# A change to a kernel

A Trainium2 kernel in raw Bass. Each change is traced through the code before it is run; then its result is given, and at the end why.

## The inputs

The reference program's inputs, by name, type and shape:

~~~text
r_dense: float32 [2048, 13]
r_sparse_idx: int32 [2048, 26]
L0_rec_emb_tables: float32 [26, 12500, 64]
L0_rec_dw1: float32 [13, 64]
L0_rec_db1: float32 [64]
L0_rec_dw2: float32 [64, 64]
L0_rec_db2: float32 [64]
L0_rec_ow1: float32 [2079, 512]
L0_rec_ob1: float32 [512]
L0_rec_ow2: float32 [512, 256]
L0_rec_ob2: float32 [256]
L0_rec_ow3: float32 [256, 128]
L0_rec_ob3: float32 [128]
L0_rec_ow4: float32 [128, 1]
L0_rec_ob4: float32 [1]
~~~

## The kernel

This version passes the check below. Lines that stand in the diff are not repeated here, as marked.

~~~python
from contextlib import ExitStack
import numpy as np
import concourse.bass as bass
from concourse import mybir
F32 = mybir.dt.float32
I32 = mybir.dt.int32
U32 = mybir.dt.uint32
# ... lines 8 to 16 stand in the diff
    idx: bass.AP,
    first: bass.AP,
    table: bass.AP,
    dw1: bass.AP,
    dw2: bass.AP,
    ow1: bass.AP,
    ow1_pairs: bass.AP,
    ow2: bass.AP,
    ow3: bass.AP,
    ow4: bass.AP,
    biases: bass.AP,
    ident: bass.AP,
    out: bass.AP,
    V: int,
):
# ... lines 32 to 51 stand in the diff
        def psum(name, shape):
            return ctx.enter_context(nc.psum_tensor(name, shape, F32))
# ... lines 54 to 73 stand in the diff
        dw1_sb = sb("dw1_sb", [ND, D])
        dw2_sb = sb("dw2_sb", [D, D])
        w1_sb = sb("w1_sb", [P, NP, H1])
        w1d_sb = sb("w1d_sb", [D, H1])
        w1p_sb = sb("w1p_sb", [PR, PC, H1])
# ... lines 79 to 136 stand in the diff
            sp.dma_start(ident_sb[:], ident).then_inc(ident_in, 16)
            for n, (a, b) in enumerate(GROUPS):
                sp.dma_start(w1_sb[:, a:b, :], w1_dram[:, a:b, :]).then_inc(w1_in[n], 16)
            sp.dma_start(w1d_sb[:], ow1[0:D, :]).then_inc(w1x_in, 16)
            sp.dma_start(w1p_sb[:], ow1_pairs.rearrange("(c r) n -> r c n", r=PR)).then_inc(w1x_in, 16)
# ... lines 142 to 171 stand in the diff
                else:
# ... lines 173 to 244 stand in the diff
            act.dma_start(bias_sb[:], biases).then_inc(dense_w_in, 16)
            act.dma_start(dense_sb[:], dense_t).then_inc(dense_w_in, 16)
            act.dma_start(dw1_sb[:], dw1).then_inc(dense_w_in, 16)
            act.dma_start(dw2_sb[:], dw2).then_inc(dense_w_in, 16)
            act.wait_ge(dense_w_in, 4 * 16)
            for c in range(B // CHUNK):
                cols = slice(c * CHUNK, (c + 1) * CHUNK)
                act.wait_ge(dense1_done, c + 1)
                nc.scalar.activation(dense_h[:, cols], gram_ps[0:D, c, :], ACT.Relu,
                                     bias=bias_sb[0:D, DB1:DB1 + 1]).then_inc(dense_h_ready, 1)
            for c in range(B // CHUNK):
                cols = slice(c * CHUNK, (c + 1) * CHUNK)
                act.wait_ge(dense2_done, c + 1)
# ... lines 258 to 312 stand in the diff
            for c in range(B // CHUNK):
                nc.tensor.matmul(gram_ps[0:D, c, :], dw1_sb[:], dense_sb[:, c * CHUNK:(c + 1) * CHUNK],
                                 start=True, stop=True).then_inc(dense1_done, 1)
            for c in range(B // CHUNK):
                pe.wait_ge(dense_h_ready, c + 1)
# ... lines 318 to 471 stand in the diff
    for f in range(n):
        for g in range(f + 1, n):
            number[f, g] = len(number)
    order = []
    for s in range(slots):
        for d in range(1, deltas + 1):
            f, g = emb_of_slot[s], emb_of_slot[(s + d) % slots]
            order.append(number[min(f, g), max(f, g)])
    return order
def kernel(**inputs):
    import numpy as _np
    import concourse.bacc as _bacc
    from concourse import mybir as _mybir
    from concourse.bass_utils import run_bass_kernel_spmd as _run
    x = {k.removeprefix("L0_rec_"): _np.asarray(v) for k, v in inputs.items()}
# ... lines 487 to 504 stand in the diff
        "first_dram": _np.stack([base, idx[:, 0]], axis=1),
        "table_dram": x["emb_tables"].reshape(NF * V, D),
        "dw1_dram": x["dw1"],
        "dw2_dram": x["dw2"],
        "ow1_dram": x["ow1"],
        "ow1_pairs_dram": ow1_pairs,
        "ow2_dram": x["ow2"],
        "ow3_dram": x["ow3"],
        "ow4_dram": x["ow4"],
        "biases_dram": biases,
        "ident_dram": _np.eye(P, dtype=_np.float32),
    }
    arrays = {k: _np.ascontiguousarray(v) for k, v in arrays.items()}
    nc = _bacc.Bacc("TRN2", target_bir_lowering=False, num_devices=1)
    args = [nc.dram_tensor(k, a.shape, _mybir.dt.from_np(a.dtype), kind="ExternalInput").ap()
            for k, a in arrays.items()]
    args.append(nc.dram_tensor("out_dram", (B, 1), F32, kind="ExternalOutput").ap())
    kernel_body(nc, *args, V)
    r = _run(nc, [arrays], core_ids=[0])
    return r.results[0]["out_dram"]
~~~

## The check

Each version is built for the chip and then run in the instruction-level simulator with its race detector on. The run must end, and the outputs must be finite and agree with the reference within bounds. A version can fail by a data race, a semaphore race, a deadlock, NaN or inf, wrong values, a read of memory that it has not written, or a refusal by the build. The simulator fills memory that was never written with NaN and refuses most reads of bytes that still belong to an earlier tile.

## Change 1, to the kernel above

~~~diff
--- before.py
+++ after.py
@@ -8,9 +8,8 @@
 ALU = mybir.AluOpType
 ACT = mybir.ActivationFunctionType
 P = 128
-TILES = 2
-GRAM_PARTS = 8
 GROUPS = [(0, 4), (4, 8), (8, 12), (12, 13)]
+BATCH = 4
 def kernel_body(
     nc: bass.Bass,
     dense_t: bass.AP,
@@ -32,20 +31,25 @@
     ND, B = dense_t.shape
     D = dw1.shape[1]
     H1, H2, H3 = ow1.shape[1], ow2.shape[1], ow3.shape[1]
-    N = TILES * P
-    MACROS = B // N
-    NF = idx.shape[2] // TILES
+    TILES = B // P
+    NF = idx.shape[2]
     NP = NF // 2
     SLOTS = NF + 1
     NDELTA = (SLOTS - 1) // 2
+    NPAIR = SLOTS * NDELTA
     QUAD = 32
     PC = 3
-    PR = SLOTS // PC * NDELTA
+    PR = ow1_pairs.shape[0] // PC
     M1, M2 = H1 // P, H2 // P
     CHUNK = 512
-    COLS = TILES * NF
-    BANK_OUTS = [(0, 1), (2, 3)]
-    assert SLOTS % PC == 0 and PR <= P and 2 * D == P and H3 == P and GROUPS[-1][1] == NP
+    RING = 4
+    NG = len(GROUPS)
+    N = BATCH * P
+    BATCHES = TILES // BATCH
+    SETS = P // QUAD
+    HALF = QUAD // 2
+    GCOLS = SETS * SLOTS
+    assert PR * PC >= NPAIR + 1 and PR <= P and 2 * D == P and H3 == P and H1 == CHUNK and GROUPS[-1][1] == NP
     with ExitStack() as ctx:
         def sb(name, shape, dt=F32):
             return ctx.enter_context(nc.sbuf_tensor(name, shape, dt))
@@ -54,20 +58,21 @@
         def sem(name):
             return ctx.enter_context(nc.semaphore(name))
         tr_ps = psum("tr_ps", [P, 2, CHUNK])
-        l1_ps = psum("l1_ps", [P, 2, CHUNK])
-        gram_ps = psum("gram_ps", [P, 2 * TILES, CHUNK])
-        SMALL = 2
-        idx_raw = sb("idx_raw", [P, MACROS, COLS], I32)
-        first_sb = sb("first_sb", [P, 2, COLS], I32)
-        wrap = sb("wrap", [P, MACROS, COLS])
-        idx_f = sb("idx_f", [P, MACROS, COLS])
-        all_rows = sb("all_rows", [P, (MACROS + 1) * COLS], U32)
+        gram_ps = psum("gram_ps", [P, SETS, CHUNK])
+        l1_ps = psum("l1_ps", [P, CHUNK])
+        top_ps = psum("top_ps", [P, CHUNK])
+        first_sb = sb("first_sb", [P, 2, NF], I32)
+        idx_raw = sb("idx_raw", [P, TILES, NF], I32)
+        wrap = sb("wrap", [P, TILES, NF])
+        idx_f = sb("idx_f", [P, TILES, NF])
         rows = sb("rows", [P, TILES, NF], U32)
-        emb = sb("emb", [P, TILES, NP, 2 * D])
-        feat = sb("feat", [P, QUAD, N])
-        gram_b = sb("gram_b", [P, TILES, SLOTS + NDELTA, QUAD])
-        pairs_b = sb("pairs_b", [P, TILES, SLOTS, NDELTA])
-        pairs = sb("pairs", [PR, PC, N])
+        emb = sb("emb", [P, RING, NP, 2 * D])
+        feat = [sb(f"feat{i}", [P, NP, P]) for i in range(2)]
+        slots = [sb(f"slots{i}", [D, QUAD, SETS, QUAD]) for i in range(2)]
+        gram_c = sb("gram_c", [P, QUAD, SLOTS])
+        gram_b = sb("gram_b", [P, SLOTS + NDELTA, QUAD])
+        pairs_b = sb("pairs_b", [P, PC * PR])
+        pairs = sb("pairs", [PR, PC, P])
         dense_sb = sb("dense_sb", [ND, B])
         dense_h = sb("dense_h", [D, B])
         dense_e = sb("dense_e", [D, B])
@@ -79,58 +84,58 @@
         w2_sb = sb("w2_sb", [P, M1, H2])
         w3_sb = sb("w3_sb", [P, M2, H3])
         w4_sb = sb("w4_sb", [P, 1])
-        bias_sb = sb("bias_sb", [P, 10])
+        bias_sb = sb("bias_sb", [P, 6])
         ident_sb = sb("ident_sb", [P, P])
-        h1 = sb("h1", [P, M1, N])
+        h1 = sb("h1", [P, H1])
+        h1t = [sb(f"h1t{i}", [P, M1, N]) for i in range(2)]
         h2 = sb("h2", [P, M2, N])
         h3 = sb("h3", [P, N])
         y = sb("y", [1, B])
-        OB1, OB2, OB3 = 0, M1, M1 + M2
-        DB1, DB2, OB4 = OB3 + 1, OB3 + 2, OB3 + 3
+        OB2, OB3, DB1, DB2, OB4 = 0, M2, M2 + 1, M2 + 2, M2 + 3
         first_in = sem("first_in")
         idx_in = sem("idx_in")
-        gather_turn = sem("gather_turn")
-        gram_turn = sem("gram_turn")
         dense_w_in = sem("dense_w_in")
         ident_in = sem("ident_in")
-        w1_in = [sem(f"w1_in{n}") for n in range(len(GROUPS))]
+        w1_in = [sem(f"w1_in{n}") for n in range(NG)]
         w1x_in = sem("w1x_in")
         w234_in = sem("w234_in")
-        gathered = [[sem(f"gathered{t}_{n}") for n in range(NP)] for t in range(TILES)]
+        gathered = [[sem(f"gathered{r}_{n}") for n in range(NG)] for r in range(RING)]
         out_stored = sem("out_stored")
         idx_step = sem("idx_step")
-        rows_done = sem("rows_done")
         rows_in = sem("rows_in")
-        zeros_in = sem("zeros_in")
-        gram_turned = sem("gram_turned")
-        dve_evac = sem("dve_evac")
-        h1_dve = sem("h1_dve")
-        h2_dve = sem("h2_dve")
-        h3_ready = sem("h3_ready")
+        consts_in = sem("consts_in")
+        dense1_done = sem("dense1_done")
+        dense2_done = sem("dense2_done")
         dense_h_ready = sem("dense_h_ready")
         dense_e_ready = sem("dense_e_ready")
-        dense_in = sem("dense_in")
-        act_evac = sem("act_evac")
+        transposed = sem("transposed")
+        feat_act = sem("feat_act")
+        feat_dve = sem("feat_dve")
+        dense_slot = sem("dense_slot")
+        gram_done = sem("gram_done")
+        gram_act = sem("gram_act")
+        gram_dve = sem("gram_dve")
+        gram_turned = sem("gram_turned")
         gram_ext = sem("gram_ext")
         pairs_picked = sem("pairs_picked")
-        h1_act = sem("h1_act")
+        pairs_turned = sem("pairs_turned")
+        pairs_in = sem("pairs_in")
+        l1_done = sem("l1_done")
+        h1_ready = sem("h1_ready")
+        h1_turned = sem("h1_turned")
+        h1t_ready = sem("h1t_ready")
+        l2_done = sem("l2_done")
         h2_act = sem("h2_act")
+        h2_dve = sem("h2_dve")
+        l3_done = sem("l3_done")
+        h3_ready = sem("h3_ready")
+        l4_done = sem("l4_done")
         y_ready = sem("y_ready")
-        dense1_done = sem("dense1_done")
-        dense2_done = sem("dense2_done")
-        transposed = sem("transposed")
-        gram_done = sem("gram_done")
-        pairs_done = sem("pairs_done")
-        l1_done = sem("l1_done")
-        l2_done = sem("l2_done")
-        l3_done = sem("l3_done")
-        l4_done = sem("l4_done")
-        TR_A, TR_B = [1, 2, 3, 4], [5, 6, 7, 8]
-        EV_A, EV_B = [1, 1, 2, 2], [3, 3, 5, 4]
-        EV_PAIRS = [4, 5]
-        TR_N, EV_N = 8, 5
         w1_dram = ow1[D:D + NP * P, :].rearrange("(k p) n -> p k n", p=P)
         block = ctx.enter_context(nc.Block())
+        def closes(t):
+            b, late = divmod(t - BATCH - 1, BATCH)
+            return b if late == 0 and 0 <= b < BATCHES - 1 else None
         @block.sync
         def _(sp):
             sp.dma_start(first_sb[:], first).then_inc(first_in, 16)
@@ -142,30 +147,25 @@
             sp.dma_start(w2_sb[:], ow2.rearrange("(k p) n -> p k n", p=P)).then_inc(w234_in, 16)
             sp.dma_start(w3_sb[:], ow3.rearrange("(k p) n -> p k n", p=P)).then_inc(w234_in, 16)
             sp.dma_start(w4_sb[:], ow4).then_inc(w234_in, 16)
-            sp.wait_ge(y_ready, MACROS)
+            sp.wait_ge(y_ready, BATCHES)
             sp.dma_start(out.rearrange("b o -> o b"), y[:]).then_inc(out_stored, 16)
             sp.wait_ge(out_stored, 16)
         @block.gpsimd
         def _(pool):
-            def gather(t):
-                for k in range(NP):
-                    for e in range(2):
-                        c = 2 * k + e
+            for t in range(TILES):
+                pool.wait_ge(rows_in, min(t, 1) + 1)
+                if t >= 1:
+                    pool.wait_ge(transposed, (t - 1) * NG + 2)
+                for n, (a, b) in enumerate(GROUPS):
+                    for c in range(2 * a, 2 * b):
                         pool.indirect_dma_start(
-                            out=emb[:, t, k, e * D:(e + 1) * D], out_offset=None, in_=table,
+                            out=emb[:, t % RING, c // 2, c % 2 * D:(c % 2 + 1) * D], out_offset=None, in_=table,
                             in_offset=bass.IndirectOffsetOnAxis(ap=rows[:, t, c:c + 1], axis=0),
-                        ).then_inc(gathered[t][k], 16)
-            with pool.Fori(0, MACROS) as m:
-                for t in range(TILES):
-                    pool.wait_ge(rows_in, m * TILES + t + 1)
-                    pool.sem_inc(gather_turn, 1)
-                    gather(t)
+                        ).then_inc(gathered[t % RING][n], 16)
         @block.vector
         def _(dve):
-            def next_rows(m, t):
-                nc.vector.tensor_copy(rows[:, t, :], all_rows[:, bass.ds(m * COLS + t * NF, NF)]).then_inc(rows_in, 1)
             step = 0
-            for a, b in ((0, 1), (1, MACROS)):
+            for a, b in ((0, 1), (1, TILES)):
                 if a == 0:
                     dve.wait_ge(first_in, 16)
                     r = first_sb[:, 1:2, :]
@@ -173,72 +173,75 @@
                     dve.wait_ge(idx_in, 16)
                     r = idx_raw[:, a:b, :]
                 w, f = wrap[:, a:b, :], idx_f[:, a:b, :]
-                base = first_sb[:, 0:1, :].to_broadcast([P, b - a, COLS])
+                base = first_sb[:, 0:1, :].to_broadcast([P, b - a, NF])
                 nc.vector.tensor_scalar(w, r, 0.0, float(V), ALU.is_lt, ALU.mult).then_inc(idx_step, 1)
                 dve.wait_ge(idx_step, step + 1)
                 nc.vector.scalar_tensor_tensor(out=f, in0=r, scalar=float(-V), in1=w,
                                                op0=ALU.max, op1=ALU.add).then_inc(idx_step, 1)
                 dve.wait_ge(idx_step, step + 2)
-                if a == 0:
-                    for t in range(TILES):
-                        cols = slice(t * NF, (t + 1) * NF)
-                        nc.vector.scalar_tensor_tensor(out=rows[:, t, :], in0=f[:, 0, cols], scalar=float(V - 1),
-                                                       in1=base[:, 0, cols], op0=ALU.min,
-                                                       op1=ALU.add).then_inc(rows_in, 1)
-                else:
-                    nc.vector.scalar_tensor_tensor(
-                        out=all_rows[:, a * COLS:b * COLS].rearrange("p (m c) -> p m c", c=COLS), in0=f,
-                        scalar=float(V - 1), in1=base, op0=ALU.min, op1=ALU.add).then_inc(rows_done, 1)
+                nc.vector.scalar_tensor_tensor(out=rows[:, a:b, :], in0=f, scalar=float(V - 1), in1=base,
+                                               op0=ALU.min, op1=ALU.add).then_inc(rows_in, 1)
                 step += 2
-            nc.vector.memset(all_rows[:, MACROS * COLS:], 0).then_inc(rows_done, 1)
-            nc.vector.memset(feat[0:D, SLOTS:QUAD, :], 0.0).then_inc(zeros_in, 1)
-            def evac_features(m, t, n):
+            for i in range(2):
+                nc.vector.memset(slots[i][:, :, :, SLOTS:QUAD], 0.0).then_inc(consts_in, 1)
+            nc.vector.memset(pairs_b[:, NPAIR:NPAIR + 1], 1.0).then_inc(consts_in, 1)
+            nc.vector.memset(pairs_b[:, NPAIR + 1:PC * PR], 0.0).then_inc(consts_in, 1)
+            dve.wait_ge(dense_w_in, 4 * 16)
+            def slot_features(t, n):
                 a, b = GROUPS[n]
-                cols = slice(t * P, (t + 1) * P)
-                src = tr_ps[:, n % 2, 0:(b - a) * P].rearrange("p (k c) -> p k c", c=P)
-                dve.wait_ge(transposed, m * TR_N + (TR_A, TR_B)[t][n])
-                nc.vector.tensor_copy(feat[:, a:b, cols], src)
-                nc.vector.tensor_copy(feat[0:D, NP + a:NP + b, cols], src[D:P]).then_inc(dve_evac, 1)
-            def turn_gram(m, t):
-                dve.wait_ge(gram_done, m * TILES + t + 1)
-                src = gram_ps[:, 2 * t:2 * t + 2, :].rearrange("p k (j g) -> p g (k j)", g=QUAD)[:, 0:SLOTS, :]
-                nc.vector.transpose(gram_b[:, t, 0:SLOTS, :], src).then_inc(gram_turned, 1)
-            def hidden2(m):
-                dve.wait_ge(l2_done, (m + 1) * M2)
-                nc.vector.tensor_scalar(h2[:, 1, :], gram_ps[:, SMALL + 1, 0:N], bias_sb[:, OB2 + 1:OB2 + 2], 0.0,
+                dve.wait_ge(transposed, t * NG + n + 1)
+                for e in range(2):
+                    src = tr_ps[e * D:(e + 1) * D, n % 2, 0:(b - a) * P].rearrange(
+                        "p (k c i) -> p i c k", c=SETS, i=QUAD)
+                    last = nc.vector.tensor_copy(slots[t % 2][:, :, :, e * NP + a:e * NP + b], src)
+                last.then_inc(feat_dve, 1)
+            def pairs_copy(t):
+                dve.wait_ge(pairs_turned, t + 1)
+                nc.vector.tensor_copy(pairs[:], tr_ps[0:PR, 1, P:P + PC * P].rearrange(
+                    "p (c b) -> p c b", b=P)).then_inc(pairs_in, 1)
+            def hidden1_turn(t):
+                dve.wait_ge(h1_turned, t + 1)
+                c = t % BATCH * P
+                nc.vector.tensor_copy(h1t[t // BATCH % 2][:, :, c:c + P],
+                                      top_ps[:].rearrange("p (m b) -> p m b", b=P)).then_inc(h1t_ready, 1)
+            def gram_copies(t, half):
+                dve.wait_ge(gram_done, 2 * t + half + 1)
+                for q in (2, 3):
+                    src = gram_ps[q * QUAD:(q + 1) * QUAD, :, q * SLOTS:q * SLOTS + (SETS - 1) * GCOLS + SLOTS]
+                    src = bass.AP(tensor=src.tensor, offset=src.offset,
+                                  ap=[src.ap[0], [CHUNK, SETS], [GCOLS, SETS], [1, SLOTS]])
+                    last = nc.vector.tensor_copy(
+                        gram_c[q * QUAD:(q + 1) * QUAD, half * HALF:(half + 1) * HALF, :].rearrange(
+                            "p (k r) g -> p k r g", r=SETS), src)
+                last.then_inc(gram_dve, 1)
+            def turn_gram(t):
+                dve.wait_ge(gram_act, 2 * t + 2)
+                dve.wait_ge(gram_dve, 2 * t + 2)
+                nc.vector.transpose(gram_b[:, 0:SLOTS, :],
+                                    gram_c[:].rearrange("p i g -> p g i")).then_inc(gram_turned, 1)
+            def hidden2(b):
+                dve.wait_ge(l2_done, b * M2 + 2)
+                nc.vector.tensor_scalar(h2[:, 1, :], top_ps[:], bias_sb[:, OB2 + 1:OB2 + 2], 0.0,
                                         ALU.add, ALU.max).then_inc(h2_dve, 1)
-            def hidden3(m):
-                dve.wait_ge(l3_done, m + 1)
-                nc.vector.tensor_scalar(h3[:], gram_ps[:, SMALL, 0:N], bias_sb[:, OB3:OB3 + 1], 0.0,
-                                        ALU.add, ALU.max).then_inc(h3_ready, 1)
-            def body(m, before):
-                evac_features(m, 0, 1)
-                if before is not None:
-                    hidden2(before)
-                evac_features(m, 0, 3)
-                if before is not None:
-                    hidden3(before)
-                next_rows(m + 1, 0)
-                turn_gram(m, 0)
-                evac_features(m, 1, 1)
-                evac_features(m, 1, 3)
-                next_rows(m + 1, 1)
-                turn_gram(m, 1)
-                dve.wait_ge(pairs_done, m * TILES + 2)
-                nc.vector.tensor_copy(pairs[:, :, P:2 * P],
-                                      tr_ps[0:PR, 1, 0:PC * P].rearrange("p (c b) -> p c b", b=P)).then_inc(dve_evac, 1)
-                dve.wait_ge(l1_done, m * 2 + 2)
-                for j in (2, 3):
-                    last = nc.vector.tensor_scalar(h1[:, j, :], l1_ps[:, 1, (j - 2) * N:(j - 1) * N],
-                                                   bias_sb[:, OB1 + j:OB1 + j + 1], 0.0, ALU.add, ALU.max)
-                last.then_inc(h1_dve, 1)
-            dve.wait_ge(dense_w_in, 4 * 16)
-            dve.wait_ge(rows_done, 2)
-            body(0, None)
-            with dve.Fori(1, MACROS) as m:
-                body(m, m - 1)
-            hidden2(MACROS - 1)
-            hidden3(MACROS - 1)
+            for t in range(TILES + 2):
+                if t < TILES:
+                    slot_features(t, 0)
+                    slot_features(t, 1)
+                    slot_features(t, 2)
+                if t >= 2:
+                    hidden1_turn(t - 2)
+                if t < TILES:
+                    slot_features(t, 3)
+                if 1 <= t <= TILES:
+                    pairs_copy(t - 1)
+                if t < TILES:
+                    gram_copies(t, 0)
+                    gram_copies(t, 1)
+                if closes(t) is not None:
+                    hidden2(closes(t))
+                if t < TILES:
+                    turn_gram(t)
+            hidden2(BATCHES - 1)
         @block.scalar
         def _(act):
             act.dma_start(idx_raw[:], idx).then_inc(idx_in, 16)
@@ -258,55 +261,70 @@
                 nc.scalar.activation(dense_e[:, cols], gram_ps[0:D, c, :], ACT.Relu,
                                      bias=bias_sb[0:D, DB2:DB2 + 1]).then_inc(dense_e_ready, 1)
             act.wait_ge(dense_e_ready, B // CHUNK)
-            def evac_features(m, t, n):
+            def evac_features(t, n):
                 a, b = GROUPS[n]
-                cols = slice(t * P, (t + 1) * P)
                 src = tr_ps[:, n % 2, 0:(b - a) * P].rearrange("p (k c) -> p k c", c=P)
-                act.wait_ge(transposed, m * TR_N + (TR_A, TR_B)[t][n])
-                nc.scalar.copy(feat[:, a:b, cols], src)
-                nc.scalar.copy(feat[0:D, NP + a:NP + b, cols], src[D:P]).then_inc(act_evac, 1)
-            def pick_pairs(m, t):
-                act.wait_ge(gram_turned, m * TILES + t + 1)
-                nc.scalar.copy(gram_b[:, t, SLOTS:SLOTS + NDELTA, SLOTS - NDELTA:SLOTS],
-                               gram_b[:, t, 0:NDELTA, SLOTS - NDELTA:SLOTS]).then_inc(gram_ext, 1)
-                act.wait_ge(gram_ext, m * TILES + t + 1)
-                flat = gram_b[:, t, :, :].rearrange("p g f -> p (g f)")
+                act.wait_ge(transposed, t * NG + n + 1)
+                nc.scalar.copy(feat[t % 2][:, a:b, :], src).then_inc(feat_act, 1)
+            def gram_copies(t, half):
+                act.wait_ge(gram_done, 2 * t + half + 1)
+                for q in (0, 1):
+                    src = gram_ps[q * QUAD:(q + 1) * QUAD, :, q * SLOTS:q * SLOTS + (SETS - 1) * GCOLS + SLOTS]
+                    src = bass.AP(tensor=src.tensor, offset=src.offset,
+                                  ap=[src.ap[0], [CHUNK, SETS], [GCOLS, SETS], [1, SLOTS]])
+                    last = nc.scalar.copy(
+                        gram_c[q * QUAD:(q + 1) * QUAD, half * HALF:(half + 1) * HALF, :].rearrange(
+                            "p (k r) g -> p k r g", r=SETS), src)
+                last.then_inc(gram_act, 1)
+            def pick_pairs(t):
+                act.wait_ge(gram_turned, t + 1)
+                nc.scalar.copy(gram_b[:, SLOTS:SLOTS + NDELTA, SLOTS - NDELTA:SLOTS],
+                               gram_b[:, 0:NDELTA, SLOTS - NDELTA:SLOTS]).then_inc(gram_ext, 1)
+                act.wait_ge(gram_ext, t + 1)
+                flat = gram_b[:].rearrange("p g f -> p (g f)")
                 src = bass.AP(tensor=flat.tensor, offset=flat.offset + QUAD,
                               ap=[flat.ap[0], [QUAD + 1, SLOTS], [QUAD, NDELTA]])
-                nc.scalar.copy(pairs_b[:, t, :, :], src).then_inc(pairs_picked, 1)
-            def hidden2(m):
-                act.wait_ge(l2_done, m * M2 + 1)
-                nc.scalar.activation(h2[:, 0, :], gram_ps[:, SMALL, 0:N], ACT.Relu,
+                nc.scalar.copy(pairs_b[:, 0:NPAIR].rearrange("p (s d) -> p s d", d=NDELTA), src).then_inc(
+                    pairs_picked, 1)
+            def hidden1(t):
+                act.wait_ge(l1_done, t + 1)
+                nc.scalar.activation(h1[:], l1_ps[:], ACT.Relu).then_inc(h1_ready, 1)
+            def hidden2(b):
+                act.wait_ge(l2_done, b * M2 + 1)
+                nc.scalar.activation(h2[:, 0, :], top_ps[:], ACT.Relu,
                                      bias=bias_sb[:, OB2:OB2 + 1]).then_inc(h2_act, 1)
-            def result(m):
-                act.wait_ge(l4_done, m + 1)
-                nc.scalar.activation(y[0:1, bass.ds(m * N, N)], gram_ps[0:1, SMALL + 1, 0:N], ACT.Identity,
+            def hidden3(b):
+                act.wait_ge(l3_done, b + 1)
+                nc.scalar.activation(h3[:], top_ps[:], ACT.Relu,
+                                     bias=bias_sb[:, OB3:OB3 + 1]).then_inc(h3_ready, 1)
+            def result(b):
+                act.wait_ge(l4_done, b + 1)
+                nc.scalar.activation(y[0:1, b * N:(b + 1) * N], top_ps[0:1, :], ACT.Identity,
                                      bias=bias_sb[0:1, OB4:OB4 + 1]).then_inc(y_ready, 1)
-            def body(m, before):
-                evac_features(m, 0, 0)
-                nc.scalar.copy(feat[0:D, NF, :], dense_e[:, bass.ds(m * N, N)]).then_inc(dense_in, 1)
-                if before is not None:
-                    hidden2(before)
-                evac_features(m, 0, 2)
-                if before is not None:
-                    result(before)
-                evac_features(m, 1, 0)
-                pick_pairs(m, 0)
-                act.wait_ge(pairs_done, m * TILES + 1)
-                nc.scalar.copy(pairs[:, :, 0:P],
-                               tr_ps[0:PR, 0, 0:PC * P].rearrange("p (c b) -> p c b", b=P)).then_inc(act_evac, 1)
-                evac_features(m, 1, 2)
-                pick_pairs(m, 1)
-                act.wait_ge(l1_done, m * 2 + 1)
-                for j in (0, 1):
-                    last = nc.scalar.activation(h1[:, j, :], l1_ps[:, 0, j * N:(j + 1) * N], ACT.Relu,
-                                                bias=bias_sb[:, OB1 + j:OB1 + j + 1])
-                last.then_inc(h1_act, 1)
-            body(0, None)
-            with act.Fori(1, MACROS) as m:
-                body(m, m - 1)
-            hidden2(MACROS - 1)
-            result(MACROS - 1)
+            for t in range(TILES + 1):
+                if t < TILES:
+                    nc.scalar.copy(slots[t % 2][:, :, :, NF], dense_e[:, t * P:(t + 1) * P].rearrange(
+                        "p (c i) -> p i c", i=QUAD)).then_inc(dense_slot, 1)
+                    evac_features(t, 0)
+                    evac_features(t, 1)
+                if closes(t - 1) is not None:
+                    result(closes(t - 1))
+                if t < TILES:
+                    evac_features(t, 2)
+                    evac_features(t, 3)
+                    gram_copies(t, 0)
+                if closes(t) is not None:
+                    hidden2(closes(t))
+                if t < TILES:
+                    gram_copies(t, 1)
+                    pick_pairs(t)
+                if closes(t) is not None:
+                    hidden3(closes(t))
+                if 1 <= t:
+                    hidden1(t - 1)
+            hidden2(BATCHES - 1)
+            hidden3(BATCHES - 1)
+            result(BATCHES - 1)
         @block.tensor
         def _(pe):
             pe.wait_ge(dense_w_in, 4 * 16)
@@ -318,154 +336,129 @@
                 nc.tensor.matmul(gram_ps[0:D, c, :], dw2_sb[:], dense_h[:, c * CHUNK:(c + 1) * CHUNK],
                                  start=True, stop=True).then_inc(dense2_done, 1)
             pe.wait_ge(ident_in, 16)
-            def transposes(m, t, n):
-                evac = (act_evac, dve_evac)[n % 2]
-                before = {(0, 0): 0, (0, 1): 0, (0, 2): EV_A[0], (0, 3): EV_A[1],
-                          (1, 0): EV_A[2], (1, 1): EV_A[3], (1, 2): EV_PAIRS[0], (1, 3): EV_B[1]}[t, n]
-                pe.wait_ge(evac, m * EV_N + before)
+            pe.wait_ge(consts_in, 4)
+            pe.wait_ge(dense_e_ready, B // CHUNK)
+            def transposes(t, n):
                 a, b = GROUPS[n]
+                free = t * NG + n - 1
+                if free > 0:
+                    pe.wait_ge(feat_act, free)
+                    pe.wait_ge(feat_dve, free)
+                if n == 1 and t >= 2:
+                    pe.wait_ge(pairs_in, t - 1)
+                pe.wait_ge(gathered[t % RING][n], (t // RING + 1) * 32 * (b - a))
                 for k in range(a, b):
-                    pe.wait_ge(gathered[t][k], m * 32 + 32)
-                    last = nc.tensor.transpose(tr_ps[:, n % 2, (k - a) * P:(k - a + 1) * P], emb[:, t, k, :],
+                    last = nc.tensor.transpose(tr_ps[:, n % 2, (k - a) * P:(k - a + 1) * P], emb[:, t % RING, k, :],
                                                ident_sb[:])
                 last.then_inc(transposed, 1)
-            def layer1(w, x, outs=range(M1), tiles=range(TILES), first=False, last=False):
-                lo, n = tiles[0] * P, len(tiles) * P
-                for j in outs:
-                    c = j % 2 * N + lo
-                    mm = nc.tensor.matmul(l1_ps[:, j // 2, c:c + n], w[:, j * P:(j + 1) * P], x[:, lo:lo + n],
-                                          start=first and j % 2 == 0, stop=last, skip_group_check=True)
-                    if last and j % 2 == 1:
-                        mm.then_inc(l1_done, 1)
-            def features1(k, outs=range(M1), tiles=range(TILES)):
-                layer1(w1_sb[:, k, :], feat[:, k, :], outs, tiles)
-            def features_in(m, t, n):
-                pe.wait_ge((act_evac, dve_evac)[n % 2], m * EV_N + (EV_A, EV_B)[t][n])
-            def gram_begins():
-                pe.sem_inc(gram_turn, 1)
-            def gram(t, part):
-                n = QUAD // GRAM_PARTS
-                for j in range(part * n, (part + 1) * n):
-                    for q in range(P // QUAD):
-                        s = t * P + q * QUAD + j
-                        c = j % 16 * QUAD
-                        mm = nc.tensor.matmul(gram_ps[q * QUAD:(q + 1) * QUAD, 2 * t + j // 16, c:c + SLOTS],
-                                              feat[0:D, :, s], feat[0:D, 0:SLOTS, s], start=True, stop=True)
-                if part == GRAM_PARTS - 1:
-                    mm.then_inc(gram_done, 1)
-            def turn_pairs(m, t):
-                pe.wait_ge(pairs_picked, m * TILES + t + 1)
-                pe.wait_ge((act_evac, dve_evac)[t], m * EV_N + EV_PAIRS[t] - 1)
-                flat = pairs_b[:, t, :, :].rearrange("p f d -> p (f d)")
+            def turn_pairs(t):
+                pe.wait_ge(pairs_picked, t + 1)
                 for c in range(PC):
-                    mm = nc.tensor.transpose(tr_ps[0:PR, t, c * P:(c + 1) * P], flat[:, c * PR:(c + 1) * PR],
-                                             ident_sb[:])
-                mm.then_inc(pairs_done, 1)
-            def layer2(m, j):
+                    mm = nc.tensor.transpose(tr_ps[0:PR, 1, (c + 1) * P:(c + 2) * P],
+                                             pairs_b[:, c * PR:(c + 1) * PR], ident_sb[:])
+                mm.then_inc(pairs_turned, 1)
+            def gram(t, half):
+                if half == 0:
+                    pe.wait_ge(dense_slot, t + 1)
+                    pe.wait_ge(feat_act, (t + 1) * NG)
+                    pe.wait_ge(feat_dve, (t + 1) * NG)
+                if 2 * t + half > 0:
+                    pe.wait_ge(gram_act, 2 * t + half)
+                    pe.wait_ge(gram_dve, 2 * t + half)
+                for i in range(half * HALF, (half + 1) * HALF):
+                    k, r = i % HALF // SETS, i % SETS
+                    mm = nc.tensor.matmul(gram_ps[:, k, r * GCOLS:(r + 1) * GCOLS], slots[t % 2][:, i].rearrange("p c f -> p (c f)"),
+                                          slots[t % 2][:, i, :, 0:SLOTS],
+                                          start=True, stop=True)
+                mm.then_inc(gram_done, 1)
+            def layer1_begins(t):
+                if t >= 1:
+                    pe.wait_ge(h1_ready, t)
+                if t == 0:
+                    pe.wait_ge(w1x_in, 32)
+                    for s in w1_in:
+                        pe.wait_ge(s, 16)
+                nc.tensor.matmul(l1_ps[:], dense_e[:, t * P:(t + 1) * P], w1d_sb[:], start=True, stop=False)
+            def layer1(t, ks):
+                for k in ks:
+                    nc.tensor.matmul(l1_ps[:], feat[t % 2][:, k, :], w1_sb[:, k, :], start=False, stop=False)
+            def layer1_pairs(t):
+                pe.wait_ge(pairs_in, t + 1)
+                for c in range(PC):
+                    mm = nc.tensor.matmul(l1_ps[:], pairs[:, c, :], w1p_sb[:, c, :], start=False, stop=c == PC - 1)
+                mm.then_inc(l1_done, 1)
+            def turn_hidden1(t):
+                pe.wait_ge(h1_ready, t + 1)
+                if t >= 1:
+                    pe.wait_ge(h1t_ready, t)
+                if t >= BATCH + 2 and (t - 2) % BATCH == 0:
+                    pe.wait_ge(y_ready, t // BATCH)
+                for m in range(M1):
+                    mm = nc.tensor.transpose(top_ps[:, m * P:(m + 1) * P], h1[:, m * P:(m + 1) * P], ident_sb[:])
+                mm.then_inc(h1_turned, 1)
+            def layer2(b, j):
+                if j == 0:
+                    if b == 0:
+                        pe.wait_ge(w234_in, 48)
+                    pe.wait_ge(h1t_ready, (b + 1) * BATCH)
+                else:
+                    pe.wait_ge(h2_act, b + 1)
                 for k in range(M1):
-                    if j == 0 and k in (0, 2):
-                        pe.wait_ge((h1_act, h1_dve)[k // 2], m + 1)
-                    mm = nc.tensor.matmul(gram_ps[:, SMALL + j, 0:N], w2_sb[:, k, j * P:(j + 1) * P], h1[:, k, :],
+                    mm = nc.tensor.matmul(top_ps[:], w2_sb[:, k, j * P:(j + 1) * P], h1t[b % 2][:, k, :],
                                           start=(k == 0), stop=(k == M1 - 1))
                 mm.then_inc(l2_done, 1)
-            def layer3(m):
+            def layer3(b):
+                pe.wait_ge(h2_act, b + 1)
+                pe.wait_ge(h2_dve, b + 1)
                 for k in range(M2):
-                    pe.wait_ge((h2_act, h2_dve)[k], m + 1)
-                    mm = nc.tensor.matmul(gram_ps[:, SMALL, 0:N], w3_sb[:, k, :], h2[:, k, :],
+                    mm = nc.tensor.matmul(top_ps[:], w3_sb[:, k, :], h2[:, k, :],
                                           start=(k == 0), stop=(k == M2 - 1))
                 mm.then_inc(l3_done, 1)
-            def layer4(m):
-                pe.wait_ge(h3_ready, m + 1)
-                nc.tensor.matmul(gram_ps[0:1, SMALL + 1, 0:N], w4_sb[:], h3[:], start=True, stop=True).then_inc(l4_done, 1)
-            def body(m, before):
-                transposes(m, 0, 0)
-                transposes(m, 0, 1)
-                if before is not None:
-                    layer2(before, 0)
-                    layer2(before, 1)
-                pe.wait_ge(h1_act, m)
-                pe.wait_ge(h1_dve, m)
-                pe.wait_ge(dense_in, m + 1)
-                layer1(w1d_sb[:], feat[0:D, NF, :], first=True)
-                features_in(m, 0, 0)
-                for k in (0, 1):
-                    features1(k, tiles=[0])
-                transposes(m, 0, 2)
-                if before is not None:
-                    layer3(before)
-                transposes(m, 0, 3)
-                features1(2, tiles=[0])
-                for n in (1, 2, 3):
-                    features_in(m, 0, n)
-                gram_begins()
-                gram(0, 0)
-                features1(3, BANK_OUTS[0], tiles=[0])
-                gram(0, 1)
-                if before is not None:
-                    layer4(before)
-                gram(0, 2)
-                features1(3, BANK_OUTS[1], tiles=[0])
-                gram(0, 3)
-                features1(4, BANK_OUTS[0], tiles=[0])
-                gram(0, 4)
-                features1(4, BANK_OUTS[1], tiles=[0])
-                gram(0, 5)
-                features1(5, BANK_OUTS[0], tiles=[0])
-                transposes(m, 1, 0)
-                gram(0, 6)
-                features1(5, BANK_OUTS[1], tiles=[0])
-                gram(0, 7)
-                features_in(m, 1, 0)
-                for k in (0, 1):
-                    features1(k, tiles=[1])
-                for k in (6, 7, 8):
-                    features1(k, tiles=[0])
-                transposes(m, 1, 1)
-                for k in (2, 3):
-                    features1(k, tiles=[1])
-                turn_pairs(m, 0)
-                features_in(m, 1, 1)
-                for k in (4, 5, 6):
-                    features1(k, tiles=[1])
-                pe.wait_ge(act_evac, m * EV_N + EV_PAIRS[0])
-                for c in range(PC):
-                    layer1(w1p_sb[:, c, :], pairs[:, c, :], tiles=[0])
-                transposes(m, 1, 2)
-                features1(7, tiles=[1])
-                features1(9, tiles=[0])
-                transposes(m, 1, 3)
-                features_in(m, 1, 2)
-                features1(8, tiles=[1])
-                if before is not None:
-                    pe.wait_ge(y_ready, m)
-                features_in(m, 1, 3)
-                gram_begins()
-                for n in range(GRAM_PARTS):
-                    gram(1, n)
-                    if n < 2:
-                        features1(9, BANK_OUTS[n], tiles=[1])
-                    elif n < 2 + M1:
-                        features1(10, [n - 2])
-                features1(11)
-                features1(12, [0])
-                turn_pairs(m, 1)
-                features1(12, [1, 2, 3])
-                pe.wait_ge(dve_evac, m * EV_N + EV_PAIRS[1])
-                for outs in BANK_OUTS:
-                    for c in range(PC):
-                        layer1(w1p_sb[:, c, :], pairs[:, c, :], outs, [1], last=(c == PC - 1))
-            pe.wait_ge(zeros_in, 1)
-            for s in w1_in:
-                pe.wait_ge(s, 16)
-            pe.wait_ge(w1x_in, 32)
-            pe.wait_ge(w234_in, 48)
-            body(0, None)
-            with pe.Fori(1, MACROS) as m:
-                body(m, m - 1)
-            layer2(MACROS - 1, 0)
-            layer2(MACROS - 1, 1)
-            layer3(MACROS - 1)
-            layer4(MACROS - 1)
+            def layer4(b):
+                pe.wait_ge(h3_ready, b + 1)
+                nc.tensor.matmul(top_ps[0:1, :], w4_sb[:], h3[:], start=True, stop=True).then_inc(l4_done, 1)
+            for t in range(TILES + 1):
+                front, back = t < TILES, t >= 1
+                if front:
+                    transposes(t, 0)
+                    transposes(t, 1)
+                if closes(t - 1) is not None:
+                    layer4(closes(t - 1))
+                if back:
+                    layer1_begins(t - 1)
+                    layer1(t - 1, (0, 1))
+                if front:
+                    transposes(t, 2)
+                if t >= 2:
+                    turn_hidden1(t - 2)
+                if back:
+                    layer1(t - 1, (2, 3))
+                if front:
+                    transposes(t, 3)
+                if back:
+                    turn_pairs(t - 1)
+                    layer1(t - 1, (4,))
+                if front:
+                    gram(t, 0)
+                if closes(t) is not None:
+                    layer2(closes(t), 0)
+                if back:
+                    layer1(t - 1, (5, 6, 7, 8))
+                if front:
+                    gram(t, 1)
+                if closes(t) is not None:
+                    layer2(closes(t), 1)
+                if back:
+                    layer1(t - 1, (9, 10, 11, 12))
+                if closes(t) is not None:
+                    layer3(closes(t))
+                if back:
+                    layer1_pairs(t - 1)
+            turn_hidden1(TILES - 1)
+            layer2(BATCHES - 1, 0)
+            layer2(BATCHES - 1, 1)
+            layer3(BATCHES - 1)
+            layer4(BATCHES - 1)
 def pair_rows(slots, deltas, emb_of_slot):
     n = len(emb_of_slot)
     number = {}
@@ -487,18 +480,19 @@
     NF, V, D = x["emb_tables"].shape
     B = x["r_dense"].shape[0]
     NP, SLOTS = NF // 2, NF + 1
-    macros = B // (TILES * P)
-    idx = x["r_sparse_idx"].reshape(macros, TILES, P, NF).transpose(2, 0, 1, 3).reshape(P, macros, TILES * NF)
+    tiles = B // P
+    idx = x["r_sparse_idx"].reshape(tiles, P, NF).transpose(1, 0, 2)
     emb_of_slot = [2 * k + 1 for k in range(NP)] + [2 * k + 2 for k in range(NP)] + [0]
-    ow1_pairs = x["ow1"][SLOTS * D:][_np.array(pair_rows(SLOTS, NF // 2, emb_of_slot))]
-    biases = _np.zeros((P, 10), _np.float32)
-    biases[:, 0:4] = x["ob1"].reshape(4, P).T
-    biases[:, 4:6] = x["ob2"].reshape(2, P).T
-    biases[:, 6] = x["ob3"]
-    biases[0:D, 7] = x["db1"]
-    biases[0:D, 8] = x["db2"]
-    biases[0, 9] = x["ob4"][0]
-    base = _np.tile(_np.arange(NF, dtype=_np.int32) * V, (P, TILES))
+    ow1_pairs = _np.zeros((3 * 118, x["ow1"].shape[1]), _np.float32)
+    ow1_pairs[0:351] = x["ow1"][SLOTS * D:][_np.array(pair_rows(SLOTS, NF // 2, emb_of_slot))]
+    ow1_pairs[351] = x["ob1"]
+    biases = _np.zeros((P, 6), _np.float32)
+    biases[:, 0:2] = x["ob2"].reshape(2, P).T
+    biases[:, 2] = x["ob3"]
+    biases[0:D, 3] = x["db1"]
+    biases[0:D, 4] = x["db2"]
+    biases[0, 5] = x["ob4"][0]
+    base = _np.tile(_np.arange(NF, dtype=_np.int32) * V, (P, 1))
     arrays = {
         "dense_t_dram": x["r_dense"].T,
         "idx_dram": idx,
~~~

### Trace

1. The diff, in its order.
- Constants: BATCH=4, RING=4, SETS=4, HALF=16, GCOLS=108. NF=26, SLOTS=27, NDELTA=13, NPAIR=351, PR=118. `gram_ps[0:D, c, :]` on four banks allows B=2048, so TILES=16 and BATCHES=4.
- PSUM: `tr_ps` 2 banks, `gram_ps` 4, `l1_ps` 1, `top_ps` 1.
- SBUF: `rows` for all tiles, `emb` ring of 4, two `feat`, two `slots`, `gram_c`, smaller `gram_b`, flat `pairs_b`, `h1`, two `h1t`; the first-layer bias moves into `ow1_pairs` row 351.
- Semaphores: `gathered[4][4]`, `consts_in`, `feat_act/dve`, `gram_act/dve`, `pairs_in`, `h1_turned`, `h1t_ready`, and others.
- Pool, DVE, ACT, PE: `Fori` loops become unrolled loops, with `closes(t)` placing the upper layers.
- Host: index layout, padded pair rows, six bias columns.

2. Space. PSUM is 2+4+1+1 = 8 banks, exactly full. SBUF: the large terms are `emb` 26624, `feat` 13312, `slots` 32768, `w1_sb` 26624, `h1t` 16384, three dense buffers 24576 and `y` 8192. The whole list comes to about 189400 bytes, well below 208 KiB. This closes.

3. Rows and gathers. Tile 0 needs `rows_in` 1, the others 2; the second pass writes `rows[:, 1:16, :]`. Does gather t overwrite `emb[:, t % RING]` too early? Its slot was last read by transposes of t-4, whose count is 4(t-3). The wait is `(t - 1) * NG + 2`; at t=4 that is 14 against the 4 needed. The `gathered` target is 32(b-a) per round, which is 2(b-a) DMAs of 16, and the next round cannot start before PE has passed the earlier wait. Closed.

4. Slots. Table 2k goes to slot k and table 2k+1 to slot 13+k, with dense in slot 26, which matches `emb_of_slot`. The padding is set by the memsets before `pe.wait_ge(consts_in, 4)`. Reuse of `slots[t % 2]` is held by both writers' earlier waits on `gram_done` 2(t-2)+2. Reuse of `feat[t % 2]` is held on ACT by `act.wait_ge(l1_done, t + 1)` in `hidden1(t-2)`, one iteration before.

5. Gram. Each matmul gives [128, 108], four of them to a bank, 432 columns. The moving operand is [64, 4, 27] against a two-dimensional output of 108; the element counts agree, and the printed code does not settle whether the builder wants equal ranks. Diagonal block q starts at column 27q, and the copy pattern `[CHUNK, SETS], [GCOLS, SETS], [1, SLOTS]` picks it. ACT takes quadrants 0 and 1, DVE 2 and 3. The next half waits for both counts. `turn_gram` waits for both at 2t+2, and 32x32 blocks over (f, i) give `gram_b[p, g, f]`. The picked addresses 32+33s+32d mean g=s+d+1, f=s. The largest g is 39, inside 40, and the wrapped ones have s of at least 14, where the extension is written.

6. Pairs. 3*118 = 354 columns: 351 products, a one for the bias row, two zeros. `pairs_b` is rewritten at t only after `gram_turned` t+1, which DVE reaches after `pairs_turned` t. Values close.

7. The `tr_ps` banks. Transposes (t, n) wait for 4t+n-1 on both `feat_act` and `feat_dve`, so the same bank's previous group is out. Then `turn_pairs(t-1)` writes bank 1, columns 128 to 511, straight after transposes (t, 3) wrote columns 0 to 127 of bank 1. Do the readers of group 3 finish first? PE waits only for `pairs_picked` t, raised in ACT's iteration t-1, before `evac_features(t, 3)`. Nothing orders the PE write against the ACT and DVE reads of that bank, in quadrants they share. The bytes are disjoint, but the Trainium skill's PSUM page says a PE write and an ACT or DVE read of one bank and quadrant at once is a collision, whatever the columns. ACT and DVE also read each group from the same bank with no order; that page counts read against read as well. Whether the simulator flags these is not shown. First met at t=1 for the pair write.

8. `top_ps` is shared by h1 transposes and layers 2 to 4. `closes(t)` gives divmod(t-5, 4): t=5 gives 0, t=9 gives 1, t=13 gives 2. PE iteration 5: `turn_hidden1(3)`, `layer2(0,0)` after `h1t_ready` 4, `layer2(0,1)` after `h2_act` 1, `layer3(0)` after both h2 counts. These are ordered.

9. PE iteration 6: `closes(5)` is 0, so `layer4(0)` writes `top_ps[0:1, :]` and raises `l4_done`. ACT's `result(0)` then reads `top_ps[0:1, :]`. The next PE write of `top_ps` is `turn_hidden1(t - 2)` = `turn_hidden1(4)` in that same iteration. Does it wait for `y_ready`? The guard is `if t >= BATCH + 2 and (t - 2) % BATCH == 0`, with the function's own t=4: 4 >= 6 is false. The guard first fires for argument 6, in iteration 8, two iterations late.

10. Could another wait order them? `h1_ready` 5 comes from `hidden1(4)`, at the end of ACT iteration 5, before `result(0)`. `h1t_ready` 4 dates from iteration 5. `transposes(6, 2)` between them waits `feat_act` 25, which is `evac_features(6, 0)`; ACT runs `evac_features(6, 0)`, `evac_features(6, 1)`, then `result(0)`, so 25 does not cover the result. `transposes(6, 1)` needs `pairs_in` 5 and 24 evacuations, all earlier. `layer1_begins(5)` needs `h1_ready` 5. `transposes(6, 3)`, which would need 26, comes after `turn_hidden1(4)`, and 26 still precedes the result. No path leads from the read of `top_ps` to the PE write.

11. The same at argument 8 after `layer4(1)` (8-2=6, 6%4=2) and at argument 12 after `layer4(2)`. The bytes overlap: row 0, all 512 columns. If the transpose wins, y is wrong as well, but the unordered pair exists on every schedule.

12. Deadlock. At t=5: ACT `hidden2(0)` needs `layer2(0,0)`, which needs DVE `hidden1_turn(3)`, placed before `slot_features(5, 3)`; PE turned it before `transposes(5, 3)`. DVE `hidden2(0)` needs `h2_act` 1, raised before ACT's second `gram_copies`. `turn_gram(5)` then releases `pick_pairs(5)`, and `hidden3(0)` follows. The late `y_ready` wait at argument 14 wants 3, raised by `result(2)` in iteration 14, while PE is then in 16. The tail drains through `hidden1_turn(15)` at DVE t=17. No cycle.

13. Weighing. The unordered overlap on `top_ps` between `result(0)` and `turn_hidden1(4)` is certain by the printed waits; the bank sharing in `tr_ps` is met earlier and belongs to the same kind if it is detected. Wrong y would be a consequence of the race. The matmul operand's rank is a small chance of refusal. The forecast is a data race report.

Verdict before the run: it fails with a data race (chance of passing: 5 in 100).

### Result

The version failed with a data race.

~~~text
PsumBankConflict: PSUM bank conflict (core 0): Activation READ(tr_ps) and the earlier DVE READ(tr_ps) both use PSUM bank 0, partitions 0-31, and nothing orders them: the earlier instruction is DVE instruction #11 and engine Activation is only synchronized with DVE instructions through #10.
Prior Instruction I-1367 : DVE TensorCopy wait:S[transposed]>=1 out=[dt.float32@slots0_set:[[4096, 64], [32, 128], [1, 4]]] in=[dt.float32@tr_ps_set:[[1024, 64], [1, 32], [32, 4], [128, 4]]] 
Current Instruction I-1801 : ACT TensorCopy wait:S[transposed]>=1 out=[dt.float32@feat0_set:[[1664, 128], [1, 512]]] in=[dt.float32@tr_ps_set:[[1024, 128], [1, 512]]]  update:S[feat_act]++1
~~~

## Trying a fix

Step 7 found it: ACT I-1801, `evac_features(0, 0)`, and DVE #11 (I-1367), `slot_features(0, 0)`, both read `tr_ps` bank 0 and wait only for `transposed` 1. ACT must follow `feat_dve`. Step 7's pair write and steps 9 to 11's late `y_ready` guard are mended too.

~~~diff
--- before.py
+++ after.py
@@ -266,4 +266,5 @@
                 src = tr_ps[:, n % 2, 0:(b - a) * P].rearrange("p (k c) -> p k c", c=P)
                 act.wait_ge(transposed, t * NG + n + 1)
+                act.wait_ge(feat_dve, t * NG + n + 1)
                 nc.scalar.copy(feat[t % 2][:, a:b, :], src).then_inc(feat_act, 1)
             def gram_copies(t, half):
@@ -354,4 +355,6 @@
             def turn_pairs(t):
                 pe.wait_ge(pairs_picked, t + 1)
+                pe.wait_ge(feat_act, min(t + 2, TILES) * NG)
+                pe.wait_ge(feat_dve, min(t + 2, TILES) * NG)
                 for c in range(PC):
                     mm = nc.tensor.transpose(tr_ps[0:PR, 1, (c + 1) * P:(c + 2) * P],
@@ -392,5 +395,5 @@
                 if t >= 1:
                     pe.wait_ge(h1t_ready, t)
-                if t >= BATCH + 2 and (t - 2) % BATCH == 0:
+                if t >= BATCH and t % BATCH == 0:
                     pe.wait_ge(y_ready, t // BATCH)
                 for m in range(M1):
~~~

ACT now reads each group after DVE. The pair write follows both reads of group 3, capped at 64 for the last tile. Arguments 4, 8 and 12 wait for `y_ready` 1, 2 and 3, each raised by a `result` that needs only earlier PE work. No wait cycle appears; the main doubt is a value or access-pattern fault that the early stop hid. Chance of passing: 82 in 100.

The patched version passed the check.

The run confirms that the three edits together satisfy the check; it was not run on a chip. This cures the fault: ACT's read of each group follows DVE's. Given up is the overlap of those two reads, and the pair transposes now wait for both evacuations of group 3. The added `feat_dve` wait in `turn_pairs` is redundant, since `feat_act` already follows it. The `turn_pairs` and `y_ready` edits were not tested alone.

## Why change 1 failed

The deciding rule, from the Trainium skill's PSUM page, is that two engines on one bank and 32-partition quadrant need an order, reads included. In the first kernel ACT evacuated groups 0 and 2 and DVE groups 1 and 3, so each group had one reader. The hazard is real on a chip when the two reads overlap in time: the page reports the error for ACT-read with DVE-read, and mostly wrong data for colliding readers.

The trace in hindsight. Step 7 found the reported pair of reads, but left its detection open and dated only the pair write, t=1. Step 13 rested the forecast on `top_ps` instead, so the real cause was reached only in part. The message settles the doubt: read against read is flagged, at t=0.

The other two faults were not run to a report. Neither is in the patched version: `turn_pairs` waits for both counts of the later tile's group 3, and `t % BATCH == 0` makes `turn_hidden1(4)` wait for `y_ready` 1. Step 1's B=2048 was inferred from the bank count, and the space sum used it.

To carry over. When a change makes a second engine read a PSUM tile directly, check every pair of accesses by different engines, reads included, per bank and 32-partition quadrant from the first tile on: two reads that only the same semaphore count releases have no order between them and can collide.
